# A change to a kernel

A Trainium2 kernel in raw Bass. Each change is traced through the code before it is run; then its result is given, and at the end why.

## The kernel

This version passes the check below. Parts that the changes do not touch are left out, as marked.

~~~python
import concourse.bass as bass
from concourse import mybir
from contextlib import ExitStack
F32 = mybir.dt.float32
F32R = mybir.dt.float32r
F16 = mybir.dt.float16
I32 = mybir.dt.int32
U32 = mybir.dt.uint32
ALU = mybir.AluOpType
ACT = mybir.ActivationFunctionType
AX = mybir.AxisListType
class Tally:
    def __init__(self, sem):
        self.sem, self.n, self.off = sem, 0, 0
    def mark(self, ins):
        ins.then_inc(self.sem, 1)
        self.n += 1
        return self.n + self.off
    def now(self):
        return self.n + self.off
def program(nc, x, src, dst, rel, ln_w, w_rel, w_root, conv_b, wo, rw, rb, w1, b1, w2, b2, sw1, sb1, sw2, sb2, out):
    N, D = x.shape
    E = src.shape[0]
    R, _, F = w_rel.shape
    NE, _, HID = w1.shape
    NS = sw1.shape[0]
    NX = NE + NS
    P = 128
    T = -(-N // P)
    rows = [min(P, N - t * P) for t in range(T)]
    KD = D // P
    KH = HID // P
    NP = 628
# ... lines 34 to 41 left out
    KEYS = R * N
    WK = 126
    WD = WK // R
    NW = -(-KEYS // WK)
# ... lines 46 to 48 left out
    FK = 96
    KF = -(-F // FK)
    frows = [min(FK, F - k * FK) for k in range(KF)]
    DH = D // 2
    TOPK = 2
    NT = (TOPK * N + NE * (P - 1)) // P
# ... lines 55 to 58 left out
    with ctx:
        def sb(name, shape, dt=F32):
            return ctx.enter_context(nc.sbuf_tensor(name, shape, dt))
        def sem(name):
            return ctx.enter_context(nc.semaphore(name))
        xt = sb("xt", [P, 2, KD, NP], F32R)
        y_acc = sb("y_acc", [P, T, D])
        ident = sb("ident", [P, P])
        W_REL, W_ROOT, W_O = R * KD * F, KD * F, KF * D
        UNIT = KD * HID
        assert UNIT == KH * D
        arena_r = sb("arena_r", [P, 2 * (W_ROOT + W_REL + KF * P)], F32R)
        def cut(at, n):
            return arena_r[:, at:at + n]
        rel_at = 2 * W_ROOT
        yt_at = rel_at + 2 * W_REL
        wo_at = yt_at - 2 * W_O
        ht_at = 4 * UNIT
        assert wo_at >= rel_at and ht_at + 4 * KH * NP <= yt_at
        root_hl = [cut(i * W_ROOT, W_ROOT).rearrange("p (k f) -> p k f", k=KD) for i in range(2)]
        rel_hl = [cut(rel_at + i * W_REL, W_REL).rearrange("p (r k f) -> p r k f", r=R, k=KD) for i in range(2)]
        wo_hl = [cut(wo_at + i * W_O, W_O).rearrange("p (k n) -> p k n", k=KF) for i in range(2)]
# ... lines 81 to 90 stand in the diff
        dst_i, rel_i = (big[0:G, 5 * D + i * EG:5 * D + (i + 1) * EG].bitcast(I32) for i in range(2))
        assert 5 * D + 2 * EG <= big.shape[1]
        lnw_row = big[:, 4 * D:5 * D]
        a_t = big[:, 0:T * R * ND].rearrange("p (s r d) -> p s r d", s=T, r=R)
# ... lines 95 to 97 left out
        assert 2 * UNIT == 4 * D
        SLOT = KD * F
        raw = sb("raw", [P, 2 * SLOT])
        slot = [raw[:, i * SLOT:(i + 1) * SLOT] for i in range(2)]
# ... lines 102 to 111 stand in the diff
        h_at = {0: SLOT - 2 * R * HF, 1: SLOT - R * HF, 2: 0, 3: SLOT, 4: SLOT + R * HF}
        assert T == len(h_at) and 3 * R * HF <= SLOT and SLOT - 2 * R * HF >= D
        h_rel = [raw[:, h_at[t]:h_at[t] + R * HF].rearrange("p (r f) -> p r f", r=R) for t in range(T)]
        work = sb("work", [P, 2 * D])
# ... lines 116 to 122 left out
        key_dif = work[0:CE, dif_at:dif_at + CG * WK // 2].bitcast(F16).rearrange("p (c k) -> p c k", c=CG)
        assert dif_at + CG * WK // 2 <= 2 * D
        x3 = [work[:, i * D:(i + 1) * D] for i in range(2)]
        y_out = [work[:, i * D:(i + 1) * D] for i in range(2)]
# ... lines 127 to 136 stand in the diff
        bias_row = sb("bias_row", [P, F])
# ... lines 138 to 145 stand in the diff
        rstd = sb("rstd", [P, T])
        minus_half = sb("minus_half", [P, 1])
        rstd_1 = sb("rstd_1", [P, T])
# ... lines 149 to 164 left out
        gd = sb("gd", [P, T])
        ge = sb("ge", [P, T])
        gs = sb("gs", [P, T])
# ... lines 168 to 174 stand in the diff
        before = sb("before", [P, P], F16)
        iota_p = sb("iota_p", [P, P], F16)
        iota_t = sb("iota_t", [P, NT])
        ones_f = sb("ones_f", [P, NT])
# ... lines 179 to 181 left out
        til_end = sb("til_end", [P, NE])
        til_at = sb("til_at", [P, NE])
        place = sb("place", [P, T, NE])
        place_2 = sb("place_2", [P, 2, T, NE])
        at_f = sb("at_f", [P, 2, T])
# ... lines 187 to 196 stand in the diff
        tok_i = sb("tok_i", [P, NT], I32)
        ps = [ctx.enter_context(nc.psum_tensor(f"ps{i}", [P, 2, 512], F32)) for i in range(4)]
        def ps_rows(n):
# ... lines 200 to 202 left out
        s_lnw = sem("s_lnw")
        s_convb = sem("s_convb")
# ... lines 205 to 210 stand in the diff
        s_lo = sem("s_lo")
        s_v = sem("s_v")
# ... lines 213 to 232 left out
        s_c = sem("s_c")
# ... lines 234 to 248 left out
        s_b1t = sem("s_b1t")
        s_bt = sem("s_bt")
# ... lines 251 to 262 left out
        s_tok = sem("s_tok")
        s_idx = sem("s_idx")
        s_tab = sem("s_tab")
        s_w = sem("s_w")
        s_wt = sem("s_wt")
        s_wts = sem("s_wts")
        f_h = sem("f_h")
        f_g = sem("f_g")
        f_m = sem("f_m")
        f_hi = sem("f_hi")
# ... lines 273 to 279 stand in the diff
        s_cg = [sem(f"s_cg{i}") for i in range(NCG)]
# ... lines 281 to 290 stand in the diff
        f_acc = sem("f_acc")
        s_out = sem("s_out")
        NG = 5
        U_SW1, U_SW2 = NG, NG + NS
        block = ctx.enter_context(nc.Block())
        @block.sync
        def _(sp):
            def load_x(t):
                for at, n in row_parts(rows[t]):
                    sp.dma_start(y_acc[at:at + n, t, :], x[t * P + at:t * P + at + n, :]).then_inc(s_x[t], 16)
            def raw_free(n):
                if not isinstance(n, int) or n >= 2:
                    sp.wait_ge(s_lo, n - 1)
            load_x(0)
            load_x(1)
            sp.dma_start(lnw_row, ln_w.rearrange("(a n) -> a n", a=1).to_broadcast([P, D])).then_inc(s_lnw, 16)
# ... lines 307 to 311 left out
            sp.dma_start(bias_row[:, :], conv_b.rearrange("(a n) -> a n", a=1).to_broadcast([P, F])).then_inc(s_convb, 16)
# ... lines 313 to 315 left out
            sp.dma_start(wo_raw[0], wo[0:2 * FK, :].rearrange("(k p) n -> p k n", p=FK)).then_inc(s_wo[0], 16)
            for at, n in row_parts(frows[2]):
# ... lines 318 to 326 stand in the diff
                    sp.dma_start(xrow[t * P + at:t * P + at + n, :], x3[t % 2][at:at + n, :]).then_inc(s_x3d[t % 2], 16)
            def load_sw1(e):
                sp.dma_start(slot[1 - e][:, 0:UNIT].rearrange("p (k n) -> p k n", k=KD),
                             sw1[e].rearrange("(k p) n -> p k n", p=P)).then_inc(s_raw[1 - e], 16)
            def load_sw2(e):
                if e >= 1:
                    sp.wait_ge(s_lo, U_SW2 + e)
                sp.dma_start(sw2_raw.rearrange("p (k n) -> p k n", k=KH),
                             sw2[e].rearrange("(k p) n -> p k n", p=P)).then_inc(s_sw2, 16)
            keep_x3(0)
            keep_x3(1)
            sp.wait_ge(s_slot1, 1)
            load_sw1(0)
# ... lines 340 to 350 stand in the diff
                new = sp.value_load(tab[0:1, 1, i:i + 1], min_val=0, max_val=1)
                ring = sp.value_load(tab[0:1, 2, i:i + 1], min_val=0, max_val=1)
                if i >= 2:
                    sp.wait_ge(r_u, i - 1)
# ... lines 355 to 368 stand in the diff
                    load_sw2(1)
            for t in range(T):
                sp.wait_ge(f_acc, 4 * t + 4)
# ... lines 372 to 378 stand in the diff
                     (kf2(slot[1], KD), rel_hl[0][:, 1], rel_hl[1][:, 1]),
                     (kf2(slot[0], KD), root_hl[0], root_hl[1]),
                     (wo_raw[0], wo_hl[0][0:FK, 0:2], wo_hl[1][0:FK, 0:2]),
                     (wo_raw[1], wo_hl[0][0:frows[2], 2], wo_hl[1][0:frows[2], 2])]
        def unit_lo(eng, n):
            raw_v, hi_v, lo_v = gnn_units[n]
            eng.wait_ge(s_hi, n + 1)
            eng.tensor_tensor(lo_v, raw_v, hi_v.bitcast(F32), ALU.subtract).then_inc(s_lo, 1)
# ... lines 387 to 397 left out
        def _(pool):
            k = Tally(s_const)
            k.mark(pool.memset(ident[:, :], 0.0))
            k.mark(pool.iota(iota, [[1, NW * WK]], base=0, channel_multiplier=0,
                             allow_small_or_imprecise_dtypes=True))
            k.mark(pool.iota(first_key[:, :], [[0, 1]], base=0, channel_multiplier=WK,
                             allow_small_or_imprecise_dtypes=True))
            k.mark(pool.iota(last_key[:, :], [[0, 1]], base=WK - 1, channel_multiplier=WK,
                             allow_small_or_imprecise_dtypes=True))
            k.mark(pool.iota(down, [[-1, G]], base=G, channel_multiplier=0,
                             allow_small_or_imprecise_dtypes=True))
            k.mark(pool.iota(up, [[1, G]], base=1, channel_multiplier=0,
                             allow_small_or_imprecise_dtypes=True))
            k.mark(pool.iota(e_idx[:, :], [[1, NE]], base=0, channel_multiplier=0,
                             allow_small_or_imprecise_dtypes=True))
# ... lines 413 to 419 left out
            k.mark(pool.iota(iota_p[:, :], [[1, P]], base=0, channel_multiplier=0,
                             allow_small_or_imprecise_dtypes=True))
            k.mark(pool.iota(iota_t[:, :], [[1, NT]], base=0, channel_multiplier=0,
# ... lines 423 to 428 stand in the diff
            pool.wait_ge(s_const, 1)
            k.mark(pool.affine_select(out=ident[:, :], in_=ident[:, :], compare_op=ALU.not_equal, fill=1.0,
                                      base=0, pattern=[[-1, P]], channel_multiplier=1))
            assert k.n == N_CONST
            own = Tally(s_p)
            pool.wait_ge(s_const, N_CONST)
            def row_scale(t, n):
# ... lines 436 to 444 left out
                pool.tensor_scalar(nmr[0:r, t:t + 1], mv[0:r, t, 0:1], rstd[0:r, t:t + 1], -1.0,
                                   ALU.mult, ALU.mult).then_inc(s_ln, 1)
            row_scale(0, 0)
            for t in range(T):
# ... lines 449 to 452 left out
                own.mark(pool.tensor_scalar(rms[0:r, t:t + 1], sumsq[0:r, t:t + 1], 1.0 / D, 1e-6,
                                            ALU.mult, ALU.add))
                pool.wait_ge(s_p, own.n)
# ... lines 456 to 465 stand in the diff
                                   ALU.mult, ALU.add).then_inc(s_xh, 1)
            for t in range(T):
# ... lines 468 to 470 left out
            pool.wait_ge(s_idx, 1)
# ... lines 472 to 477 left out
            pool.wait_ge(r_u, NT)
            for i in range(2):
                pool.wait_ge(s_yd[i], 16 * len(range(i, NT, 2)))
# ... lines 481 to 497 left out
        def agg_views(t):
            bank = ps[2 + t % 2][0:rows[t]]
            cut = 512 - (F + 1)
# ... lines 501 to 506 left out
        @block.scalar
        def _(act):
# ... lines 509 to 516 stand in the diff
                               ps_rows(n)[:, :, 0:rows[t]], ACT.Copy).then_inc(s_xhi, 1)
            def unit_hi(n):
# ... lines 519 to 524 left out
                act.activation(hi_v, raw_v, ACT.Copy).then_inc(s_hi, 1)
            def h_out(t):
                act.wait_ge(s_h, t + 1)
                act.wait_ge(s_lo, 3)
                act.activation(h_rel[t][0:rows[t], :, 0:F], ps[h_bank(t)][0:rows[t], :, 0:F], ACT.Copy).then_inc(s_hs, 1)
            for s in range(T + 1):
                if s < T:
# ... lines 532 to 536 left out
                    v.mark(act.activation(h0[t % 2][0:r, :], y_acc[0:r, t, :], ACT.Identity,
                                          bias=nmr[0:r, t:t + 1], scale=rstd[0:r, t:t + 1]))
# ... lines 539 to 547 left out
                if s == T - 1:
                    act.wait_ge(s_win, 1)
# ... lines 550 to 556 stand in the diff
                with act.Fori(0, number) as j:
                    group = group_of(first, j)
                    for h in range(2):
                        act.wait_ge(s_eq[h], before + j + 1)
                        for c in (2 * h, 2 * h + 1):
                            ins = act.activation(key_dif[:, c, :], iota[0:CE, w * WK:(w + 1) * WK], ACT.Identity,
                                                 bias=key_t[:, c, bass.ds(group, 1)], scale=-1.0)
                        ins.then_inc(s_dif[h], 1)
            def window_out(w):
                u = w % 2
                act.wait_ge(s_c, w + 1)
# ... lines 568 to 570 left out
                act.activation(a_t[:, T - 1, :, w * WD:(w + 1) * WD],
                               ps[u][:, 1, 0:WK].rearrange("p (d r) -> p r d", r=R), ACT.Copy).then_inc(s_at, 1)
                for t in tiles_done(w):
                    h_out(t)
            for w in range(NW):
# ... lines 576 to 585 left out
                if w == NW - 2:
                    act.wait_ge(s_small, 32)
                    act.activation(rw_hl[:, :, 0, :], rw_sb[:, :, :], ACT.Copy).then_inc(s_rw, 1)
            window_out(NW - 1)
            def split_hi(e, second):
                raw_v, hi_v, _ = unit_views(e, second)
                if second:
                    act.wait_ge(s_sw2, 16 * (e + 1))
                else:
                    act.wait_ge(s_raw[1 - e], 16 * (2 + (e == 1)))
                act.activation(hi_v, raw_v, ACT.Copy).then_inc(s_hi, 1)
            def rows_out(t):
# ... lines 598 to 602 left out
                act.activation(x3[t % 2][0:r, :], y_acc[0:r, t, :], ACT.Identity,
                               bias=nmr[0:r, t:t + 1], scale=rstd[0:r, t:t + 1]).then_inc(s_x3, 1)
# ... lines 605 to 631 left out
            act.activation(g_t.rearrange("p (a n) -> p a n", a=2), ps[0][0:2 * NE, :, 0:NL],
                           ACT.Copy).then_inc(s_gts, 1)
            act.wait_ge(s_gd, 1)
            act.activation(ge[:, :], gd[:, :], ACT.Exp).then_inc(s_ge, 1)
            def hidden(q):
                act.wait_ge(f_h, q + 1)
                if q < 2:
                    act.wait_ge(s_x3d[q], 16 * sum(len(row_parts(rows[t])) for t in range(q, T, 2)))
# ... lines 640 to 648 stand in the diff
            def rows_t_out(i):
                act.wait_ge(r_t, i + 1)
                act.activation(xg_t, ps[2][:, :, :].rearrange("p a n -> p (a n)"), ACT.Copy).then_inc(r_x, 1)
# ... lines 652 to 679 stand in the diff
            def step(ins):
                v.mark(ins)
                dve.wait_ge(s_v, v.n)
            dve.wait_ge(s_const, N_CONST)
            def stats(t, n, ready, value):
# ... lines 685 to 688 left out
                dve.wait_ge(s_v, v.n)
                dve.bn_aggr(mv[0:r, t, :], st[0:r, :, :]).then_inc(s_mv, 1)
                dve.wait_ge(s_mv, n + 1)
            def split_rows_lo(t, n):
                dve.wait_ge(s_xhi, n + 1)
                cols = slice(t * P, t * P + rows[t])
                dve.tensor_tensor(xt[:, 1, :, cols], ps_rows(n)[:, :, 0:rows[t]],
                                  xt[:, 0, :, cols].bitcast(F32), ALU.subtract).then_inc(s_xlo, 1)
# ... lines 697 to 717 left out
            dve.tensor_copy(kmm_b[:, :, :], kmm[:, :].rearrange("p (a b) -> p a b", b=1)
                            .to_broadcast([G, 2, NW])).then_inc(s_kf, 1)
            stats(1, 1, s_x[1], 16)
            for s in range(1, T + 2):
# ... lines 722 to 726 left out
                if 0 <= t < T:
# ... lines 728 to 731 left out
                    dve.scalar_tensor_tensor(xn[t % 2][0:r, :], h0[t % 2][0:r, :], rms[0:r, t:t + 1],
                                             lnw_row[0:r, :], ALU.mult, ALU.mult).then_inc(s_n, 1)
# ... lines 734 to 764 left out
            def split_lo(e, second):
                raw_v, hi_v, lo_v = unit_views(e, second)
                dve.wait_ge(s_hi, (U_SW2 if second else U_SW1) + e + 1)
                dve.tensor_tensor(lo_v, raw_v, hi_v.bitcast(F32), ALU.subtract).then_inc(s_lo, 1)
            dve.wait_ge(s_convb, 16)
            for s in range(T + 2):
                t = s - 1
                if 0 <= t < T:
                    dve.wait_ge(s_yhi, t + 1)
                    for k in range(KF):
                        f, r = frows[k], rows[t]
                        ins = dve.tensor_tensor(yt_hl[1][0:f, k, 0:r], ps[2 + t % 2][0:f, 1, k * P:k * P + r],
# ... lines 777 to 805 left out
                if 0 <= t < T:
# ... lines 807 to 809 left out
                    dve.tensor_tensor(y_acc[0:r, t, :], y_acc[0:r, t, :],
                                      ps[0][0:r, :, :].rearrange("p a n -> p (a n)"), ALU.add).then_inc(s_x2, 1)
# ... lines 812 to 815 left out
            for n in range(2):
# ... lines 817 to 821 left out
                dve.wait_ge(s_v, v.n)
            for t in range(T):
                v.mark(dve.max(top[:, t, :], gate[:, t, :]))
            dve.wait_ge(s_v, v.n)
            for t in range(T):
                v.mark(dve.max_index(top_i[:, t, :], top[:, t, :], gate[:, t, :]))
            dve.wait_ge(s_v, v.n)
# ... lines 829 to 833 left out
            dve.tensor_tensor(mask[:, :, :], one_hot[:, 0], one_hot[:, 1], ALU.add).then_inc(s_mask, 1)
            dve.tensor_tensor(gd[:, :], top[:, :, 1], top[:, :, 0], ALU.subtract).then_inc(s_gd, 1)
# ... lines 836 to 857 left out
            for j in range(2):
                ins = dve.tensor_tensor(hot_hi[:, j * T:(j + 1) * T, :], hot_hi[:, j * T:(j + 1) * T, :],
                                        token[:, :].rearrange("p (t a) -> p t a", a=1).to_broadcast([P, T, NT]),
# ... lines 861 to 880 stand in the diff
            def hidden_lo(q):
                dve.wait_ge(f_hi, q + 1)
                dve.tensor_tensor(ht_hl[1][:, q, :], g_sb[q % 2], ht_hl[0][:, q, :].bitcast(F32),
                                  ALU.subtract).then_inc(f_lo, 1)
            for q in range(2):
# ... lines 886 to 891 stand in the diff
            step(dve.tensor_tensor(pr[:, 1, :], pr[:, 0, :], ge[:, :], ALU.mult))
# ... lines 893 to 910 stand in the diff
                    dve.wait_ge(s_yd[i % 2], 16 * (i // 2))
# ... lines 912 to 926 stand in the diff
                dve.wait_ge(s_cg[k % NCG], 16 * (k // NCG + 1))
                dve.wait_ge(f_acc, 2 * k)
                dve.scalar_tensor_tensor(y_acc[0:r, t, :], cg[k % NCG][0:r, :], pr[0:r, j, t:t + 1], y_acc[0:r, t, :],
                                         ALU.mult, ALU.add).then_inc(f_acc, 1)
            def add_block(b):
# ... lines 932 to 934 left out
                dve.tensor_tensor(y_acc[0:rows[t], t, h * DH:(h + 1) * DH], y_acc[0:rows[t], t, h * DH:(h + 1) * DH],
                                  ps[2 + b % 4 // 2][0:rows[t], b % 2, :], ALU.add).then_inc(f_acc, 1)
# ... lines 937 to 940 left out
        def _(pe):
            def hilo(out_ap, parts, start=True, stop=True):
                n = 3 * len(parts)
                k = 0
                for (lh, ll), (rh, rl) in parts:
                    for a, b in ((lh, rh), (lh, rl), (ll, rh)):
                        ins = pe.matmul(out_ap, a, b, start=start and k == 0, stop=stop and k == n - 1)
                        k += 1
                return ins
            for used in (*s_used, *s_eq):
                pe.sem_inc(used, 1)
            pe.wait_ge(s_const, N_CONST)
            pe.wait_ge(s_kf, 1)
            for n, v in enumerate((key_f, src_f)):
                for j in range(CG):
                    c = (CG * n + j) * G
                    pe.transpose(ps[2][0:CE, 0, c:c + G], v[:, j * CE:(j + 1) * CE], ident[0:G, 0:G])
            for n in range(2):
                ins = pe.matmul(ps[3][0:NW, 0, n * G:(n + 1) * G], kmm_b[:, n, :], ident[0:G, 0:G],
# ... lines 960 to 966 stand in the diff
                    pe.wait_ge(s_xlo, n - 1 if n < T else n)
                for k in range(KD):
# ... lines 969 to 982 left out
            for t in range(2, T):
# ... lines 984 to 986 left out
                if t >= 3:
                    pe.wait_ge(s_xlo, t - 2)
                    if t == 3:
                        pe.wait_ge(s_win, 1)
                        pe.wait_ge(s_lo, R)
                    else:
                        pe.wait_ge(s_b1t, 1)
# ... lines 994 to 1009 left out
            def window_counts(w, window):
# ... lines 1011 to 1026 left out
                at = 0
                for part in range(H_PARTS):
# ... lines 1029 to 1033 left out
                    at = end
# ... lines 1035 to 1079 left out
            def up_half(e, m, a):
                return hilo(hidden_bank(KH * e + m)[:, a, 0:NL],
                            [((sw1_hl[e][0][:, k, m * P:(m + 1) * P], sw1_hl[e][1][:, k, m * P:(m + 1) * P]),
                              (xt[:, 0, k, a * NL:(a + 1) * NL], xt[:, 1, k, a * NL:(a + 1) * NL]))
                             for k in range(KD)])
            pe.wait_ge(s_lo, 3)
            pe.wait_ge(s_at, NW)
# ... lines 1087 to 1117 left out
            pe.wait_ge(s_lo, U_SW1 + 1)
# ... lines 1119 to 1129 left out
            up_half(0, 0, 1).then_inc(f_h, 1)
            pe.wait_ge(s_gts, 1)
            for t in range(T):
                ins = pe.transpose(ps[1][0:rows[t], 0, 2 * t * NE:2 * (t + 1) * NE],
# ... lines 1134 to 1142 stand in the diff
                last = min(t, T - 1)
                for s in range(last + 1):
# ... lines 1145 to 1158 stand in the diff
                if i >= 1:
                    pe.wait_ge(r_x, i)
                for k in range(KD):
                    ins = pe.transpose(ps_rows(None)[:, k, :], xg[i % 2][:, k * P:(k + 1) * P], ident[:, :])
                ins.then_inc(r_t, 1)
# ... lines 1164 to 1215 stand in the diff
            pe.wait_ge(f_lo, 2 * KH)
            pe.wait_ge(f_g, 4)
            for b in range(2 * T):
# ... lines 1219 to 1222 left out
                    pe.wait_ge(f_acc, 2 * (b - 4) + 2)
                hilo(o, [((ht_hl[0][:, KH * e + m, cols], ht_hl[1][:, KH * e + m, cols]),
                          (sw2_hl[e][0][:, m, h * DH:(h + 1) * DH], sw2_hl[e][1][:, m, h * DH:(h + 1) * DH]))
# ... lines 1226 to 1233 stand in the diff
       "L0_gnn_wo_weight", "L0_ffn_rW", "L0_ffn_rb", "L0_ffn_W1", "L0_ffn_b1", "L0_ffn_W2", "L0_ffn_b2",
       "L0_ffn_sW1", "L0_ffn_sb1", "L0_ffn_sW2", "L0_ffn_sb2"]
# ... lines 1236 to 1248 left out
~~~

## The check

Each version is built for the chip and then run in the instruction-level simulator with its race detector on. The run must end, and the outputs must be finite and agree with the reference within bounds. A version can fail by a data race, a semaphore race, a deadlock, NaN or inf, wrong values, a read of memory that it has not written, or a refusal by the build. The simulator fills memory that was never written with NaN and refuses most reads of bytes that still belong to an earlier tile.

## Change 1, to the kernel above

~~~diff
--- before.py
+++ after.py
@@ -81,10 +81,20 @@
         yt_hl = [cut(yt_at + i * KF * P, KF * P).rearrange("p (k n) -> p k n", k=KF) for i in range(2)]
         sw1_hl = [[cut((2 * e + i) * UNIT, UNIT).rearrange("p (k n) -> p k n", k=KD) for i in range(2)]
                   for e in range(NS)]
-        sw2_hl = [[xt[:, i].rearrange("p k n -> p (k n)")[:, e * UNIT:(e + 1) * UNIT]
+        xt_flat = xt[:, :, :, :].rearrange("p a k n -> p (a k n)")
+        sw2_hl = [[xt_flat[:, (2 * e + i) * UNIT:(2 * e + i + 1) * UNIT]
                    .rearrange("p (k n) -> p k n", k=KH) for i in range(2)] for e in range(NS)]
+        B_GAP = 32
+        KB = 2 * B_GAP + NX
+        b2_hl = xt_flat[0:KB, 2 * NS * UNIT:2 * NS * UNIT + D]
+        w_t = xt_flat[0:KB, 2 * NS * UNIT + D:2 * NS * UNIT + D + NP]
         ht_hl = [cut(ht_at + i * 2 * KH * NP, 2 * KH * NP).rearrange("p (q n) -> p q n", q=2 * KH) for i in range(2)]
-        assert 2 * UNIT <= KD * NP
+        assert 2 * NS * UNIT + D + NP <= 2 * KD * NP
+        hh_at = ht_at + 4 * KH * NP
+        assert hh_at + 4 * HID <= yt_at + 2 * KF * P
+        hh = [[cut(hh_at + (2 * b + i) * HID, HID).rearrange("p (m n) -> p m n", m=KH) for i in range(2)]
+              for b in range(2)]
+        w2_hl = [[cut((2 * b + i) * UNIT, UNIT).rearrange("p (k n) -> p k n", k=KH) for i in range(2)] for b in range(2)]
         big = sb("big", [P, max(T * R * ND, 6 * D)])
         h0 = [big[:, i * D:(i + 1) * D] for i in range(2)]
         xn = [big[:, (2 + i) * D:(3 + i) * D] for i in range(2)]
@@ -102,10 +112,11 @@
         tile = sb("tile", [P, KF * D])
         wo_raw = [tile[0:FK, 0:2 * D].rearrange("p (k n) -> p k n", k=2), tile[0:frows[2], 2 * D:3 * D]]
         xg_t = tile[:, 0:D]
-        h_in = [tile[:, D + i * HID:D + (i + 1) * HID] for i in range(2)]
-        h_t = [tile[:, D + (2 + i) * HID:D + (3 + i) * HID] for i in range(2)]
-        b1_bc = [tile[:, D + (4 + i) * HID:D + (5 + i) * HID] for i in range(2)]
+        h_act = [tile[:, D + i * HID:D + (i + 1) * HID].rearrange("p (m n) -> p m n", m=KH) for i in range(2)]
         sw2_raw = sb("sw2_raw", [P, UNIT])[:, :]
+        h_in_at = D + 2 * HID + T * (P + NT)
+        h_in = [tile[:, h_in_at + i * HID:h_in_at + (i + 1) * HID] for i in range(2)]
+        assert h_in_at + 2 * HID <= KF * D
         xrow = nc.dram_tensor("xrow", [N, D], F32).ap()
         yrow = nc.dram_tensor("yrow", [NT * P, D], F32).ap()
         HF = F + 2
@@ -127,10 +138,9 @@
         g_sb = [work[:, i * NP:(i + 1) * NP] for i in range(2)]
         late = sb("late", [P, D])
         iota = late[:, 0:NW * WK // 2].bitcast(F16)
-        b2_sb = late[0:NX, :]
+        b2_raw = late[0:KB, :]
         mid = sb("mid", [P, 3 * F])
         z_sb, m_sb, e_sb = (mid[:, i * F:(i + 1) * F] for i in range(3))
-        w_t = mid[0:NX, 0:NP]
         g_t = mid[0:2 * NE, 0:NP]
         key_t = mid[0:CE, 0:CG * G].rearrange("p (j g) -> p j g", j=CG)
         src_t = mid[0:CE, CG * G:2 * CG * G].rearrange("p (j g) -> p j g", j=CG)
@@ -138,8 +148,10 @@
         rw_sb = sb("rw_sb", [P, KD, NE])
         rw_hl = sb("rw_hl", [P, KD, 2, NE], F32R)
         rb_row = sb("rb_row", [P, NE])
-        b1_rows = sb("b1_rows", [NX * KH, P])
-        b1_t = sb("b1_t", [P, NX * KH])
+        b1_rows = sb("b1_rows", [NS * KH, P])
+        b1_t = sb("b1_t", [P, NS * KH])
+        b1_sb = sb("b1_sb", [NE, HID])
+        b1_tile = sb("b1_tile", [P, KH, NT])
         zeros = sb("zeros", [1, 512], F16)
         st = sb("st", [P, 2, 6])
         mv = sb("mv", [P, T, 2])
@@ -168,7 +180,8 @@
         pr = sb("pr", [P, 2, T])
         hot = sb("hot", [P, 2, T, NE])
         e_idx = sb("e_idx", [P, NE])
-        w_sb = sb("w_sb", [P, T, NX])
+        w_sb = sb("w_sb", [P, T, KB])
+        w_hi = sb("w_hi", [P, T, NX], F32R)
         one_hot = sb("one_hot", [P, 2, T, NE])
         mask = sb("mask", [P, T, NE], F16)
         ones_h = sb("ones_h", [P, P], F16)
@@ -187,10 +200,13 @@
         at_i = sb("at_i", [P, 2, T], I32)
         at_hi = sb("at_hi", [P, 2, T], I32)
         at_lo = sb("at_lo", [P, 2, T], I32)
-        hot_lo = sb("hot_lo", [P, 2 * T, P], F16)
-        hot_hi = sb("hot_hi", [P, 2 * T, NT], F16)
-        is_past = sb("is_past", [1, NT, NE])
-        til_e = sb("til_e", [1, NT])
+        hot_lo = tile[:, D + 2 * HID:D + 2 * HID + T * P].bitcast(F16).rearrange("p (c n) -> p c n", c=2 * T)
+        hot_hi = tile[:, D + 2 * HID + T * P:D + 2 * HID + T * (P + NT)].bitcast(F16).rearrange("p (c n) -> p c n", c=2 * T)
+        is_past = sb("is_past", [NE, NT, NE])
+        til_e = sb("til_e", [NE, NT])
+        til_hot = sb("til_hot", [NE, NT])
+        e_row = sb("e_row", [NE, 1])
+        til_kept = sb("til_kept", [1, NT])
         til_new = sb("til_new", [1, NT])
         til_run = sb("til_run", [1, NT])
         tab = sb("tab", [1, 3, NT], I32)
@@ -205,6 +221,12 @@
         s_small = sem("s_small")
         s_b1 = sem("s_b1")
         s_b2 = sem("s_b2")
+        s_z = sem("s_zero")
+        s_b2hi = sem("s_btwohi")
+        s_b2lo = sem("s_btwolo")
+        s_eh = sem("s_tilehot")
+        s_bg = sem("s_bgather")
+        s_sp = [sem(f"s_spec{i}") for i in range(2)]
         s_raw = [sem(f"s_raw{i}") for i in range(2)]
         s_const = sem("s_const")
         s_hi = sem("s_hi")
@@ -273,7 +295,6 @@
         f_lo = sem("f_lo")
         s_w1 = [sem(f"s_wone{i}") for i in range(2)]
         s_w2 = [sem(f"s_wtwo{i}") for i in range(2)]
-        s_bb = [sem(f"s_bb{i}") for i in range(2)]
         s_sw2 = sem("s_stwo")
         s_xg = [sem(f"s_xg{i}") for i in range(2)]
         s_yd = [sem(f"s_yrow{i}") for i in range(2)]
@@ -281,10 +302,13 @@
         r_t = sem("r_t")
         r_x = sem("r_x")
         r_u = sem("r_u")
-        r_b = sem("r_b")
+        r_c = sem("r_c")
+        r_h = sem("r_h")
         r_g = sem("r_g")
-        r_h = sem("r_h")
-        r_ht = sem("r_ht")
+        r_hi = sem("r_hi")
+        r_lo = sem("r_lo")
+        r_w2hi = sem("r_wtwohi")
+        r_w2lo = sem("r_wtwolo")
         r_d = sem("r_d")
         r_y = sem("r_y")
         f_y = sem("f_y")
@@ -318,9 +342,10 @@
                 sp.dma_start(wo_raw[1][at:at + n], wo[2 * FK + at:2 * FK + at + n, :]).then_inc(s_wo[1], 16)
             sp.dma_start(rw_sb[:, :, :], rw.rearrange("(k p) e -> p k e", p=P)).then_inc(s_small, 16)
             sp.dma_start(rb_row[:, :], rb.rearrange("(a n) -> a n", a=1).to_broadcast([P, NE])).then_inc(s_small, 16)
-            sp.wait_ge(s_c, NW)
-            sp.dma_start(b2_sb[0:NE, :], b2).then_inc(s_b2, 16)
-            sp.dma_start(b2_sb[NE:NX, :], sb2).then_inc(s_b2, 16)
+            sp.wait_ge(s_z, 1)
+            for part in range(3):
+                sp.dma_start(b2_raw[part * B_GAP:part * B_GAP + NE, :], b2).then_inc(s_b2, 16)
+                sp.dma_start(b2_raw[part * B_GAP + NE:part * B_GAP + NX, :], sb2).then_inc(s_b2, 16)
             def keep_x3(t):
                 sp.wait_ge(s_x3, t + 1)
                 for at, n in row_parts(rows[t]):
@@ -340,11 +365,23 @@
             keep_x3(2)
             sp.wait_ge(s_agg, T)
             load_sw1(1)
-            for t in range(3, T):
-                keep_x3(t)
-            load_sw2(0)
             w1v = w1.rearrange("e (k p) n -> e p k n", p=P)
             w2v = w2.rearrange("e (k p) n -> e p k n", p=P)
+            def load_first_w1(e):
+                sp.dma_start(big[:, e * UNIT:(e + 1) * UNIT].rearrange("p (k n) -> p k n", k=KD), w1v[e]) \
+                    .then_inc(s_sp[e], 16)
+            def load_first_w2(e):
+                sp.wait_ge(s_lo, U_SW1 + NS - e)
+                sp.dma_start(slot[e][:, 0:UNIT].rearrange("p (k n) -> p k n", k=KH), w2v[e]).then_inc(s_sp[e], 16)
+            load_first_w1(0)
+            keep_x3(3)
+            load_first_w1(1)
+            load_first_w2(1)
+            keep_x3(4)
+            load_sw2(0)
+            load_first_w2(0)
+            for e in range(2):
+                sp.wait_ge(s_sp[e], 32)
             sp.wait_ge(s_tab, 1)
             for i in range(NT):
                 e = sp.value_load(tab[0:1, 0, i:i + 1], min_val=0, max_val=NE - 1)
@@ -355,14 +392,7 @@
                 sp.dma_start(big[:, bass.ds(ring * UNIT, UNIT)].rearrange("p (k n) -> p k n", k=KD),
                              w1v[bass.ds(e, 1)].rearrange("e p k n -> (e p) k n"), cond=new).then_inc(s_w1[i % 2], 16)
                 if i >= 2:
-                    sp.wait_ge(r_b, i - 1)
-                else:
-                    sp.wait_ge(s_lo, NG)
-                sp.dma_start(b1_bc[i % 2], b1[bass.ds(e, 1), :].to_broadcast([P, HID])).then_inc(s_bb[i % 2], 16)
-                if i >= 2:
-                    sp.wait_ge(r_d, i - 1)
-                else:
-                    sp.wait_ge(s_lo, U_SW1 + NS)
+                    sp.wait_ge(r_w2lo, i - 1)
                 sp.dma_start(raw[:, bass.ds(ring * SLOT, UNIT)].rearrange("p (k n) -> p k n", k=KH),
                              w2v[bass.ds(e, 1)].rearrange("e p k n -> (e p) k n"), cond=new).then_inc(s_w2[i % 2], 16)
                 if i == 5:
@@ -372,7 +402,7 @@
                 for at, n in row_parts(rows[t]):
                     sp.dma_start(out[t * P + at:t * P + at + n, :], y_acc[at:at + n, t, :]).then_inc(s_out, 16)
             sp.wait_ge(s_out, 16 * sum(len(row_parts(r)) for r in rows))
-        N_CONST = 19
+        N_CONST = 21
         def kf2(v, n):
             return v.rearrange("p (k n) -> p k n", k=n)
         gnn_units = [(kf2(slot[0], KD), rel_hl[0][:, 0], rel_hl[1][:, 0]),
@@ -423,6 +453,9 @@
                              allow_small_or_imprecise_dtypes=True))
             k.mark(pool.iota(token[:, :], [[P, T]], base=0, channel_multiplier=1,
                              allow_small_or_imprecise_dtypes=True))
+            k.mark(pool.iota(e_row[:, :], [[0, 1]], base=0, channel_multiplier=1,
+                             allow_small_or_imprecise_dtypes=True))
+            k.mark(pool.memset(w_sb[:, :, :], 0.0))
             pool.wait_ge(s_const, 14)
             k.mark(pool.affine_select(out=before[:, :], in_=before[:, :], compare_op=ALU.is_ge, fill=0.0,
                                       base=-1, pattern=[[1, P]], channel_multiplier=-1))
@@ -456,10 +489,14 @@
                 pool.tensor_tensor(rms[0:r, t:t + 1], rms[0:r, t:t + 1], minus_half[0:r, :],
                                    ALU.pow).then_inc(s_rms, 1)
             pool.wait_ge(s_lo, 2)
-            for n in range(2, NG):
-                unit_lo(pool, n)
+            unit_lo(pool, 2)
+            pool.wait_ge(s_lo, 3)
             for t in range(T):
                 pool.memset(h_rel[t][:, :, F:HF], 1.0).then_inc(s_ones, 1)
+            for n in range(3, NG):
+                unit_lo(pool, n)
+            pool.wait_ge(s_c, NW)
+            pool.memset(late[:, :], 0.0).then_inc(s_z, 1)
             for t in range(T):
                 r = rows[t]
                 pool.tensor_scalar(y_acc[0:r, t, :], y_acc[0:r, t, :], rstd_1[0:r, t:t + 1], nmr[0:r, t:t + 1],
@@ -509,8 +546,8 @@
             v = Tally(s_a)
             for to, frm in ((dst_i, dst), (rel_i, rel), (src_i, src)):
                 act.dma_start(to, frm.rearrange("(p e) -> p e", e=EG)).then_inc(s_edge, 16)
-            act.dma_start(b1_rows[0:NE * KH, :], b1.rearrange("e (m p) -> (e m) p", p=P)).then_inc(s_b1, 16)
-            act.dma_start(b1_rows[NE * KH:NX * KH, :], sb1.rearrange("e (m p) -> (e m) p", p=P)).then_inc(s_b1, 16)
+            act.dma_start(b1_rows[:, :], sb1.rearrange("e (m p) -> (e m) p", p=P)).then_inc(s_b1, 16)
+            act.dma_start(b1_sb[:, :], b1).then_inc(s_b1, 16)
             def split_rows(t, n):
                 act.wait_ge(s_xr, n + 1)
                 act.activation(xt[:, 0, :, t * P:t * P + rows[t]],
@@ -550,7 +587,7 @@
                     window_next = next_regs(act, -1)
                 if s == 2:
                     act.wait_ge(s_bt, 1)
-                    act.activation(b1_t[:, :], ps[2][:, 1, 0:NX * KH], ACT.Copy).then_inc(s_b1t, 1)
+                    act.activation(b1_t[:, :], ps[2][:, 1, 0:NS * KH], ACT.Copy).then_inc(s_b1t, 1)
             act.wait_ge(s_n, T)
             def window_difs(w, window):
                 first, number, before = window
@@ -640,9 +677,8 @@
                     act.wait_ge(s_xr, 2 * T)
                 else:
                     act.wait_ge(f_lo, q - 1)
-                col = NE * KH + q
                 act.activation(g_sb[q % 2].rearrange("p (a n) -> p a n", a=2), hidden_bank(q)[:, :, 0:NL],
-                               ACT.Gelu, bias=b1_t[:, col:col + 1]).then_inc(f_g, 1)
+                               ACT.Gelu, bias=b1_t[:, q:q + 1]).then_inc(f_g, 1)
             def hidden_hi(q):
                 act.wait_ge(f_m, q + 1)
                 act.activation(ht_hl[0][:, q, :], g_sb[q % 2], ACT.Copy).then_inc(f_hi, 1)
@@ -652,28 +688,58 @@
             def store_y(i):
                 act.wait_ge(r_y, i + 1)
                 act.dma_start(yrow[i * P:(i + 1) * P, :], y_out[i % 2]).then_inc(s_yd[i % 2], 16)
+            def tile_gelu(i):
+                act.wait_ge(r_h, i + 1)
+                if i == 0:
+                    act.wait_ge(s_bg, 1)
+                elif i >= 2:
+                    act.wait_ge(r_lo, i - 1)
+                for m in range(KH):
+                    ins = act.activation(h_act[i % 2][:, m, :], ps[3][:, i % 2, m * P:(m + 1) * P], ACT.Gelu,
+                                         bias=b1_tile[:, m, i:i + 1])
+                ins.then_inc(r_g, 1)
+                if i >= 2:
+                    act.wait_ge(r_d, i - 1)
+                act.wait_ge(r_g, i + 1)
+                act.activation(hh[i % 2][0], h_act[i % 2], ACT.Copy).then_inc(r_hi, 1)
+            def ring_of(i):
+                return act.value_load(tab[0:1, 2, i:i + 1], min_val=0, max_val=1)
+            def w2_hi(i, ring):
+                act.wait_ge(s_w2[i % 2], 16 * (i // 2 + 1))
+                if i >= 2:
+                    act.wait_ge(r_d, i - 1)
+                act.activation(w2_hl[i % 2][0], raw[:, bass.ds(ring * SLOT, UNIT)].rearrange("p (k n) -> p k n", k=KH),
+                               ACT.Copy).then_inc(r_w2hi, 1)
             hidden(0)
             hidden(1)
             hidden_hi(0)
             hidden_hi(1)
             hidden(2)
+            act.wait_ge(s_tab, 1)
+            rings = [ring_of(0), ring_of(1)]
+            w2_hi(0, rings[0])
             hidden(3)
             act.wait_ge(s_lo, NG)
             rows_t_out(0)
             hidden_hi(2)
             hidden_hi(3)
+            w2_hi(1, rings[1])
+            rows_t_out(1)
+            tile_gelu(0)
             for i in range(NT):
-                act.wait_ge(r_b, i + 1)
-                act.activation(h_in[i % 2], h_in[i % 2], ACT.Gelu).then_inc(r_g, 1)
+                ring_next = ring_of(i + 2) if i + 2 < NT else None
+                if i + 2 < NT:
+                    rows_t_out(i + 2)
                 if i + 1 < NT:
-                    rows_t_out(i + 1)
-                act.wait_ge(r_h, i + 1)
-                act.activation(h_t[i % 2], ps[1][:, 1, 0:HID], ACT.Copy).then_inc(r_ht, 1)
-                if i >= 1:
-                    store_y(i - 1)
-                if i in (1, 8):
-                    split_hi(i // 8, True)
-            store_y(NT - 1)
+                    tile_gelu(i + 1)
+                if i + 2 < NT:
+                    w2_hi(i + 2, ring_next)
+                store_y(i)
+                if i in (3, 9):
+                    split_hi(i // 9, True)
+                if i == 5:
+                    act.wait_ge(s_b2, 96)
+                    act.activation(b2_hl, b2_raw, ACT.Copy).then_inc(s_b2hi, 1)
         @block.vector
         def _(dve):
             v = Tally(s_v)
@@ -861,20 +927,28 @@
                                         ALU.mult)
                 ins.then_inc(s_hl, 1)
             step(dve.tensor_tensor(is_past[:, :, :],
-                                   til_end[0:1, :].rearrange("p (a e) -> p a e", a=1).to_broadcast([1, NT, NE]),
-                                   iota_t[0:1, :].rearrange("p (i a) -> p i a", a=1).to_broadcast([1, NT, NE]),
+                                   til_end[0:NE, :].rearrange("p (a e) -> p a e", a=1).to_broadcast([NE, NT, NE]),
+                                   iota_t[0:NE, :].rearrange("p (i a) -> p i a", a=1).to_broadcast([NE, NT, NE]),
                                    ALU.is_le))
             step(dve.tensor_reduce(til_e[:, :], is_past[:, :, :], AX.X, ALU.add))
             step(dve.tensor_scalar(til_e[:, :], til_e[:, :], float(NE - 1), None, ALU.min))
-            v.mark(dve.tensor_copy(tab[:, 0, :], til_e[:, :]))
+            dve.tensor_scalar(til_hot[:, :], til_e[:, :], e_row[:, :], None, ALU.is_equal).then_inc(s_eh, 1)
+            v.mark(dve.tensor_copy(tab[:, 0, :], til_e[0:1, :]))
             v.mark(dve.memset(til_new[:, 0:1], 1.0))
-            step(dve.tensor_tensor(til_new[:, 1:NT], til_e[:, 1:NT], til_e[:, 0:NT - 1], ALU.not_equal))
-            v.mark(dve.tensor_copy(tab[:, 1, :], til_new[:, :]))
-            step(dve.tensor_tensor_scan(til_run[:, :], ones_f[0:1, :], til_new[:, :], 1.0, ALU.mult, ALU.add))
+            step(dve.tensor_tensor(til_new[:, 1:NT], til_e[0:1, 1:NT], til_e[0:1, 0:NT - 1], ALU.not_equal))
+            step(dve.tensor_tensor_scan(til_run[:, :], ones_f[0:1, :], til_new[:, :], -1.0, ALU.mult, ALU.add))
             step(dve.tensor_copy(tab[:, 2, :], til_run[:, :]))
-            dve.tensor_scalar(tab[:, 2, :], tab[:, 2, :], 1, None, ALU.bitwise_and).then_inc(s_tab, 1)
+            step(dve.tensor_scalar(tab[:, 2, :], tab[:, 2, :], 1, None, ALU.bitwise_and))
+            step(dve.tensor_tensor(til_kept[:, :], til_run[:, :], til_e[0:1, :], ALU.not_equal))
+            step(dve.scalar_tensor_tensor(til_kept[:, :], til_run[:, :], 1.0, til_kept[:, :], ALU.is_gt, ALU.max))
+            dve.tensor_tensor(tab[:, 1, :], til_new[:, :], til_kept[:, :], ALU.mult).then_inc(s_tab, 1)
             dve.wait_ge(s_tok, 1)
             dve.tensor_copy(tok_i[:, :], ps[1][:, 1, 64:64 + NT]).then_inc(s_idx, 1)
+            dve.wait_ge(s_bt, 2)
+            dve.tensor_copy(b1_tile[:, :, :], ps[1][:, 1, 96:96 + KH * NT].rearrange("p (m n) -> p m n", m=KH)) \
+                .then_inc(s_bg, 1)
+            def ring_of(i):
+                return dve.value_load(tab[0:1, 2, i:i + 1], min_val=0, max_val=1)
             def hidden_scale(q):
                 dve.wait_ge(f_g, q + 1)
                 dve.tensor_scalar(g_sb[q % 2], g_sb[q % 2], 1.0 / NS, None, ALU.mult).then_inc(f_m, 1)
@@ -886,6 +960,7 @@
                 hidden_scale(q)
             for q in range(2):
                 hidden_lo(q)
+            rings = [ring_of(0), ring_of(1)]
             dve.wait_ge(s_ge, 1)
             step(dve.tensor_scalar(gs[:, :], ge[:, :], 1.0, None, ALU.add))
             step(dve.reciprocal(pr[:, 0, :], gs[:, :]))
@@ -893,18 +968,25 @@
             for j in range(2):
                 pj = pr[:, j, :].rearrange("p (t a) -> p t a", a=1).to_broadcast([P, T, NE])
                 v.mark(dve.tensor_tensor(hot[:, j], one_hot[:, j], pj, ALU.mult))
-            step(dve.memset(w_sb[:, :, NE:NX], 1.0 / NS))
-            dve.tensor_tensor(w_sb[:, :, 0:NE], hot[:, 0], hot[:, 1], ALU.add).then_inc(s_w, 1)
+            dve.wait_ge(s_v, v.n)
+            for at in (0, 2 * B_GAP):
+                v.mark(dve.memset(w_sb[:, :, at + NE:at + NX], 1.0 / NS))
+                v.mark(dve.tensor_tensor(w_sb[:, :, at:at + NE], hot[:, 0], hot[:, 1], ALU.add))
+            dve.wait_ge(s_v, v.n)
+            step(dve.tensor_copy(w_hi[:, :, :], w_sb[:, :, 0:NX]))
+            dve.tensor_tensor(w_sb[:, :, B_GAP:B_GAP + NX], w_sb[:, :, 0:NX], w_hi[:, :, :].bitcast(F32),
+                              ALU.subtract).then_inc(s_w, 1)
             for q in range(2, 4):
                 hidden_scale(q)
             for q in range(2, 4):
                 hidden_lo(q)
-            def add_b1(i):
-                dve.wait_ge(r_u, i + 1)
-                dve.wait_ge(s_bb[i % 2], 16 * (i // 2 + 1))
-                if i >= 2:
-                    dve.wait_ge(r_h, i - 1)
-                dve.tensor_tensor(h_in[i % 2], ps[1][:, 0, 0:HID], b1_bc[i % 2], ALU.add).then_inc(r_b, 1)
+            def tile_lo(i):
+                dve.wait_ge(r_hi, i + 1)
+                dve.tensor_tensor(hh[i % 2][1], h_act[i % 2], hh[i % 2][0].bitcast(F32), ALU.subtract).then_inc(r_lo, 1)
+            def w2_lo(i, ring):
+                dve.wait_ge(r_w2hi, i + 1)
+                dve.tensor_tensor(w2_hl[i % 2][1], raw[:, bass.ds(ring * SLOT, UNIT)].rearrange("p (k n) -> p k n", k=KH),
+                                  w2_hl[i % 2][0].bitcast(F32), ALU.subtract).then_inc(r_w2lo, 1)
             def keep_y(i):
                 dve.wait_ge(r_d, i + 1)
                 if i >= 2:
@@ -912,15 +994,31 @@
                 else:
                     dve.wait_ge(f_lo, 4)
                 dve.tensor_copy(y_out[i % 2], ps[0][:, :, :].rearrange("p a n -> p (a n)")).then_inc(r_y, 1)
-            add_b1(0)
+            def keep_u(i):
+                dve.wait_ge(r_u, i + 1)
+                if i >= 2:
+                    dve.wait_ge(r_h, i - 1)
+                dve.tensor_copy(h_in[i % 2], ps[1][:, i % 2, 0:HID]).then_inc(r_c, 1)
+            w2_lo(0, rings[0])
+            keep_u(0)
+            w2_lo(1, rings[1])
+            tile_lo(0)
             for i in range(NT):
+                ring_next = ring_of(i + 2) if i + 2 < NT else None
                 if i + 1 < NT:
-                    add_b1(i + 1)
+                    keep_u(i + 1)
+                    tile_lo(i + 1)
                 keep_y(i)
-                if i in (2, 9):
-                    split_lo(i // 8, True)
+                if i + 2 < NT:
+                    w2_lo(i + 2, ring_next)
+                if i in (3, 9):
+                    split_lo(i // 9, True)
+                if i == 5:
+                    dve.wait_ge(s_b2hi, 1)
+                    dve.tensor_tensor(b2_hl[2 * B_GAP:KB], b2_raw[2 * B_GAP:KB, :], b2_hl[2 * B_GAP:KB].bitcast(F32),
+                                      ALU.subtract).then_inc(s_b2lo, 1)
             dve.wait_ge(s_wt, 1)
-            dve.tensor_copy(w_t[:, 0:N], ps[1][0:NX, :, :].rearrange("p a n -> p (a n)")[:, 0:N]).then_inc(s_wts, 1)
+            dve.tensor_copy(w_t[:, 0:N], ps[1][0:KB, :, :].rearrange("p a n -> p (a n)")[:, 0:N]).then_inc(s_wts, 1)
             def add_routed(k):
                 t, j = k // 2, k % 2
                 r = rows[t]
@@ -960,7 +1058,7 @@
                                 start=True, stop=True)
             ins.then_inc(s_kt, 1)
             pe.wait_ge(s_b1, 32)
-            pe.transpose(ps[2][:, 1, 0:NX * KH], b1_rows[:, :], ident[0:NX * KH, 0:NX * KH]).then_inc(s_bt, 1)
+            pe.transpose(ps[2][:, 1, 0:NS * KH], b1_rows[:, :], ident[0:NS * KH, 0:NS * KH]).then_inc(s_bt, 1)
             def rows_t(source, ready, t, n):
                 pe.wait_ge(ready, t + 1)
                 if n >= 2:
@@ -1134,9 +1232,6 @@
                                    g_t[:, t * P:t * P + rows[t]], ident[0:2 * NE, 0:2 * NE])
             ins.then_inc(s_g, 1)
             up_half(0, 1, 1).then_inc(f_h, 1)
-            pe.wait_ge(s_lo, U_SW1 + 2)
-            up_half(1, 0, 0)
-            up_half(1, 0, 1).then_inc(f_h, 1)
             pe.wait_ge(s_mask, 1)
             for t in range(T + 1):
                 o = ps[1][:, 1, t * NE:(t + 1) * NE]
@@ -1145,14 +1240,23 @@
                     ins = pe.matmul(o, (before if s == t else ones_h)[0:rows[s], :], mask[0:rows[s], s, :],
                                     start=s == 0, stop=s == last)
             ins.then_inc(s_pos, 1)
-            pe.wait_ge(f_g, 1)
-            up_half(1, 1, 0)
+            pe.wait_ge(s_lo, U_SW1 + 2)
+            up_half(1, 0, 0)
+            up_half(1, 0, 1).then_inc(f_h, 1)
             pe.wait_ge(s_hl, 2)
             for c in range(2 * T):
                 r = rows[c % T]
                 ins = pe.matmul(ps[1][:, 1, 64:64 + NT], hot_lo[0:r, c, :], hot_hi[0:r, c, :],
                                 start=c == 0, stop=c == 2 * T - 1)
             ins.then_inc(s_tok, 1)
+            pe.wait_ge(f_g, 1)
+            up_half(1, 1, 0)
+            pe.wait_ge(s_eh, 1)
+            pe.wait_ge(s_idx, 1)
+            for m in range(KH):
+                ins = pe.matmul(ps[1][:, 1, 96 + m * NT:96 + (m + 1) * NT], b1_sb[:, m * P:(m + 1) * P], til_hot[:, :],
+                                start=True, stop=True)
+            ins.then_inc(s_bt, 1)
             up_half(1, 1, 1).then_inc(f_h, 1)
             def tile_rows(i):
                 pe.wait_ge(s_xg[i % 2], 16 * (i // 2 + 1))
@@ -1164,52 +1268,55 @@
             def tile_up(i, ring):
                 pe.wait_ge(r_x, i + 1)
                 pe.wait_ge(s_w1[i % 2], 16 * (i // 2 + 1))
-                if i >= 1:
-                    pe.wait_ge(r_b, i)
+                if i >= 2:
+                    pe.wait_ge(r_c, i - 1)
                 for k in range(KD):
-                    ins = pe.matmul(ps[1][:, 0, 0:HID], xg_t[:, k * P:(k + 1) * P],
+                    ins = pe.matmul(ps[1][:, i % 2, 0:HID], xg_t[:, k * P:(k + 1) * P],
                                     big[:, bass.ds(ring * UNIT + k * HID, HID)], start=k == 0, stop=k == KD - 1)
                 ins.then_inc(r_u, 1)
             def tile_hidden(i):
-                pe.wait_ge(r_g, i + 1)
-                if i >= 1:
-                    pe.wait_ge(r_ht, i)
+                pe.wait_ge(r_c, i + 1)
+                if i >= 2:
+                    pe.wait_ge(r_g, i - 1)
                 for m in range(KH):
-                    ins = pe.transpose(ps[1][:, 1, m * P:(m + 1) * P], h_in[i % 2][:, m * P:(m + 1) * P], ident[:, :])
+                    ins = pe.transpose(ps[3][:, i % 2, m * P:(m + 1) * P], h_in[i % 2][:, m * P:(m + 1) * P], ident[:, :])
                 ins.then_inc(r_h, 1)
-            def tile_down(i, ring):
-                pe.wait_ge(r_ht, i + 1)
-                pe.wait_ge(s_w2[i % 2], 16 * (i // 2 + 1))
+            def tile_down(i):
+                pe.wait_ge(r_lo, i + 1)
+                pe.wait_ge(r_w2lo, i + 1)
                 if i >= 1:
                     pe.wait_ge(r_y, i)
                 for h in range(2):
-                    for m in range(KH):
-                        ins = pe.matmul(ps[0][:, h, :], h_t[i % 2][:, m * P:(m + 1) * P],
-                                        raw[:, bass.ds(ring * SLOT + m * D + h * DH, DH)],
-                                        start=m == 0, stop=m == KH - 1)
+                    ins = hilo(ps[0][:, h, :], [((hh[i % 2][0][:, m, :], hh[i % 2][1][:, m, :]),
+                                                 (w2_hl[i % 2][0][:, m, h * DH:(h + 1) * DH],
+                                                  w2_hl[i % 2][1][:, m, h * DH:(h + 1) * DH])) for m in range(KH)])
                 ins.then_inc(r_d, 1)
             def ring_of(i):
                 return pe.value_load(tab[0:1, 2, i:i + 1], min_val=0, max_val=1)
             pe.wait_ge(s_tab, 1)
-            ring = ring_of(0)
+            ring_next = ring_of(0)
             pe.wait_ge(f_g, 2)
             tile_rows(0)
-            pe.wait_ge(s_idx, 1)
-            tile_up(0, ring)
+            for e in range(2):
+                pe.wait_ge(s_sp[e], 32)
+            pe.wait_ge(s_bg, 1)
+            tile_up(0, ring_next)
+            ring_next = ring_of(1)
             tile_rows(1)
+            pe.wait_ge(f_g, 4)
+            tile_hidden(0)
             for i in range(NT):
-                ring, ring_next = (ring_next if i else ring), (ring_of(i + 1) if i + 1 < NT else None)
-                tile_hidden(i)
+                ring, ring_next = ring_next, ring_of(i + 2) if i + 2 < NT else None
                 if i + 1 < NT:
-                    tile_up(i + 1, ring_next)
+                    tile_up(i + 1, ring)
                 if i + 2 < NT:
                     tile_rows(i + 2)
-                if i == 0:
-                    pe.wait_ge(f_g, 3)
-                tile_down(i, ring)
+                if i + 1 < NT:
+                    tile_hidden(i + 1)
+                tile_down(i)
             pe.wait_ge(s_w, 1)
             for t in range(T):
-                ins = pe.transpose(ps[1][:, :, :].rearrange("p a n -> p (a n)")[0:NX, t * P:t * P + rows[t]],
+                ins = pe.transpose(ps[1][:, :, :].rearrange("p a n -> p (a n)")[0:KB, t * P:t * P + rows[t]],
                                    w_sb[0:rows[t], t, :], ident[0:rows[t], 0:rows[t]])
             ins.then_inc(s_wt, 1)
             pe.wait_ge(s_lo, U_SW2 + NS)
@@ -1226,8 +1333,8 @@
                          for e in range(NS) for m in range(KH)], stop=False)
                 if b == 0:
                     pe.wait_ge(s_wts, 1)
-                    pe.wait_ge(s_b2, 32)
-                pe.matmul(o, w_t[:, t * P:t * P + rows[t]], b2_sb[:, h * DH:(h + 1) * DH],
+                    pe.wait_ge(s_b2lo, 1)
+                pe.matmul(o, w_t[:, t * P:t * P + rows[t]], b2_hl[:, h * DH:(h + 1) * DH],
                           start=False, stop=True).then_inc(f_y, 1)
     return nc
 INS = ["x", "src", "dst", "edge_type_2", "L0_gnn_ln_weight", "L0_gnn_W_rel", "L0_gnn_W_root", "L0_gnn_conv_bias",
~~~

### Trace

1. Diff, in order.
   - Views: `sw2_hl` is re-cut from `xt_flat`. `b2_hl` and `w_t` become F32R inside `xt`. `hh` and `w2_hl` are new in the arena, `h_act`, `h_in`, `hot_lo`, `hot_hi` lie in `tile`, and `b2_raw` in `late`.
   - Tensors: `b1_sb`, `b1_tile`, `w_hi`, a wider `w_sb`, `is_past`/`til_e` on NE partitions, `til_hot`, `e_row`, `til_kept`.
   - Semaphores: `s_z`, `s_b2hi`, `s_b2lo`, `s_eh`, `s_bg`, `s_sp`, `r_c`, `r_hi`, `r_lo`, `r_w2hi`, `r_w2lo`. `s_bb`, `r_b`, `r_ht` go.
   - SP: six bias DMAs, first experts' weights loaded early, b1 broadcasts gone. Pool: two constants, ones before units 3 and 4, memset of `late`.
   - ACT/DVE/PE: tile loop rebuilt with hi/lo splitting. Banks `ps[1][:, i%2]` and `ps[3][:, i%2]`.

2. Sizes. `2 * UNIT == 4 * D` with KD=8 gives D=1024, UNIT=2048, HID=256, KH=2. Five units give R=2. `xt` holds 2·8·628 = 10048 words; 8192 + 1024 + 628 = 9844 fits. `hh_at` = 8192 + 5024 = 13216, and its end 14240 must not pass 48F + 768, so F ≥ 281; F is not printed, though the old assert already needs F ≥ 276 and KF=3 allows up to 288. With NE=8 NT is about 17: `h_in_at` = 1024+512+725 = 2261, end 2773 ≤ 3072. SBUF: about 2.9 KB of `hot_*` leaves, and about 2.8 KB arrives. Growth is nil.

3. Constants. The Pool gains two marks, and `N_CONST` goes 19 to 21. Both stand after the memsets and iotas that `wait_ge(s_const, 14)` counts, so its meaning is unchanged. `w_sb` is zeroed before DVE passes `N_CONST`.

4. Does zeroing `late` hit live `iota`? The Pool waits `s_c, NW`, the same wait that let the old bias DMA overwrite it; all window matmuls are then done. SP waits `s_z, 1`, then 6 DMAs give `s_b2` = 96, the value ACT awaits. Gap rows are zero in both operands.

5. Ones moved ahead of units 3 and 4: are `raw` slots still read? `pool.wait_ge(s_lo, 3)` closes units 0 to 2; units 3 and 4 read `tile`. But `s_ones` no longer implies `s_lo` = 5. Could a DVE `split_lo(0)` then stand in for a Pool increment? The placing of that split and PE's wait for wo are left out; the printed lines show only that `s_xh`, which follows unit 4 on the Pool, precedes later work. No fault is shown, and some doubt remains.

6. Early weights. `load_first_w1(0)` follows `s_agg, T`, so `a_t` in `big` is free. `load_sw1(0)` filled slot 1, and `load_first_w2(1)` waits `s_lo` = 5+2-1 = 6, its split; `load_first_w2(0)` waits 7 for slot 0. SP waits 32 on each `s_sp` before the loop, so no overwrite meets a load in flight. ACT does not wait on `s_sp`, but `s_w2` is raised by a DMA that SP issues after that wait, a real chain. Each `s_sp` is awaited only at its full total, 32.

7. Table. The scan starts at -1, so tile 0 has run 0, ring 0. `til_kept` = max(run > 1, run != e). Run 0 with e=0 skips, run 1 with e=1 skips, run 0 with e=1 loads ring 0, run 2 with e=2 loads ring 0. All right. Each dependent DVE instruction is a `step`, which waits; the last one raises `s_tab`.

8. Ring reuse. Tile i new overwrites a ring last read by tile i-2 or earlier. `r_u, i-1` covers `big`; `r_w2lo, i-1` covers `raw`, with ACT's read before it through `r_w2hi`. At i=2 both values are 1, produced by tile 0.

9. Does `w2_hl` overwrite `sw1_hl`? `w2_hl[0]` is words 0 to 4096, expert 0's; `hidden(2)` has waited `f_h, 3`, after both halves of expert 0. `w2_hi(1)` follows `hidden(3)`, `f_h, 4`. Later `w2_hi(i)` waits `r_d, i-1`.

10. b1 gather. Tokens occupy columns 64 to 81, bias 96 to 130 of `ps[1][:, 1]`. PE waits `s_eh` and `s_idx`, so DVE's token read is finished. `til_end` has P partitions and comes from matmuls over all of them, so partitions 0 to NE are written. `s_bt` reaches 2; DVE copies, raises `s_bg`, and PE waits it before `tile_up(0)`.

11. PSUM in the loop. `tile_up(2)` waits `r_c, 1`, the copy from bank 0. `tile_hidden(0)` writes `ps[3]` after `f_g, 4`, when all shared hidden reads are over; `tile_hidden(2)` waits `r_g, 1`. `tile_down(i)` waits `r_y, i`. For `xg_t`: `rows_t_out(1)` waits `r_t` = 2, raised by transposes behind `tile_up(0)`; the Trainium skill's TensorE page says matmuls complete in program order.

12. SBUF in the loop. `h_act[i%2]` is rewritten after `r_lo, i-1`; `hh[0]` after `r_d, i-1`; `hh[1]` is reached only through `r_hi`. `h_in` reuse waits `r_h, i-1`. ACT's own read of `h_act` waits `r_g, i+1`.

13. A cycle? Trip 0: ACT w2_hi(0), hidden(3), rows 0, hi 2/3, w2_hi(1), rows 1, gelu 0. PE supplies up 0, rows 1, and hidden 0 after DVE's `keep_u(0)`. DVE lo 0 then unlocks `tile_down(0)`; before it PE needs `r_c` = 2 from `keep_u(1)`, which follows lo 0. Moves on. Middle trip, SP i=5: the tile-5 w2 load is issued before `load_sw2(1)`, which waits `s_lo` = 8 from DVE trip 3; ACT trip 3 needs only tile 5's load. Last trip: no next tile; `store_y` needs `r_y` = NT, which `keep_y(NT-1)` gives.

14. Bias product. `w_t` rows 0, 32, 64 onward hold rounded w, w minus rounded w, rounded w; `b2_hl` holds hi, hi, lo. The sum is hi·hi + lo·hi + hi·lo. The lo subtraction starts at partition 64 for both inputs, the same quadrant. `s_b2lo` and `s_wts` gate PE; `b2_hl` and `w_t` lie in `xt`, no longer read after `f_h, 4`.

15. Weighing: views, waits and counts agree wherever lines are printed. The riskiest new access is ACT's write of `w2_hl[0]` over the shared weights, closed by `hidden(2)`'s `f_h` wait of 3. The left-out order around `s_lo` keeps a smaller doubt about a semaphore race. The forecast is a pass.

Verdict before the run: it passes the check (chance of passing: 77 in 100).

### Result

The version passed the check. It also gave the right result on a Trainium2 chip.

## Why change 1 passed

A near version failed with a data race:

~~~text
PsumBankConflict: PSUM bank conflict (core 0): PE WRITE(ps1) and the earlier DVE READ(ps1) both use PSUM bank 3, partitions 0-31, and nothing orders them: the earlier instruction is DVE instruction #478 and engine PE is only synchronized with DVE instructions through #468.
Prior Instruction I-3665 : DVE TensorCopy wait:S[s_tok]>=1 out=[dt.int32@tok_i_set:[[17, 128], [1, 17]]] in=[dt.float32@ps1_set+576:[[1024, 128], [1, 17]]]  update:S[s_idx]++1
[cut]
~~~

From that version to this one:

~~~diff
--- before.py
+++ after.py
@@ -969,4 +969,5 @@
                 pj = pr[:, j, :].rearrange("p (t a) -> p t a", a=1).to_broadcast([P, T, NE])
                 v.mark(dve.tensor_tensor(hot[:, j], one_hot[:, j], pj, ALU.mult))
+            dve.wait_ge(s_v, v.n)
             for at in (0, 2 * B_GAP):
                 v.mark(dve.memset(w_sb[:, :, at + NE:at + NX], 1.0 / NS))
@@ -1252,4 +1253,5 @@
             up_half(1, 1, 0)
             pe.wait_ge(s_eh, 1)
+            pe.wait_ge(s_idx, 1)
             for m in range(KH):
                 ins = pe.matmul(ps[1][:, 1, 96 + m * NT:96 + (m + 1) * NT], b1_sb[:, m * P:(m + 1) * P], til_hot[:, :],
@@ -1296,5 +1298,6 @@
             pe.wait_ge(f_g, 2)
             tile_rows(0)
-            pe.wait_ge(s_idx, 1)
+            for e in range(2):
+                pe.wait_ge(s_sp[e], 32)
             pe.wait_ge(s_bg, 1)
             tile_up(0, ring_next)
~~~

The easiest break is bank 3, the second half of `ps[1]`. The token table is matmul output in columns 64 to 80. DVE reads it with `dve.tensor_copy(tok_i[:, :], ps[1][:, 1, 64:64 + NT])`, which raises `s_idx`. PE then writes the gathered b1 to columns 96 to 129 of the same bank.

The operand `til_hot` is guarded by `pe.wait_ge(s_eh, 1)`, but DVE raises `s_eh` before it reaches the token copy. So `s_eh` says nothing about that read. The added `pe.wait_ge(s_idx, 1)` ahead of the gather orders it.

The near version waited on `s_idx` only later, before `tile_up(0)`. Its message names the DVE TensorCopy from `ps1_set+576` (512 + 64) into `tok_i`, with a PE write to bank 3 that nothing orders after it. The PE instruction is not named, so the gather matmul is likely, and the moved wait fits. Disjoint columns do not help: the Trainium skill's PSUM page makes the collision one of bank and quadrant.

The return path holds too. DVE copies `b1_tile` after `dve.wait_ge(s_bt, 2)`, and PE waits for `s_bg` before `tile_up`, whose odd tiles write bank 3 again. The near version also lacked the `s_sp` waits on PE and one `s_v` wait; the message shows nothing of those. The chip run was reported right; no chip run of the near version is shown.

The trace in hindsight. The forecast was right. Step 10 decided it: it named `s_eh` and `s_idx` together and tied the finished token read to the gather. It did not say why `s_eh` alone falls short. Step 15 named the `w2_hl` overwrite as riskiest instead; that access is indeed closed by `f_h` at 3.

Steps 5 and 10 (`til_end` filled on all partitions) rested on left-out lines, and step 2 took F as fitting the new assert. The build and run settle the assert, and the race detector reported nothing for the `s_lo` doubt of step 5. The trace passed over the new `dve.wait_ge(s_v, v.n)` before `w_sb` and PE's `s_sp` waits.

To carry over. When a matmul is added to a PSUM bank and quadrant that another engine still reads, check that its wait covers that read, as one on a semaphore raised by that read or by a later compute instruction of the same engine does, since one raised by an earlier instruction of the same engine does not cover it, even with disjoint columns.
